# A change to a kernel

A Trainium2 kernel in Tile for eight cores. Each change is traced through the code before it is run; then its result is given, and at the end why.

## The inputs

From the reference program:

~~~python
kernel_name = 'mk_xattn_ffn_d1_seqx_r8_7d4d0a'
~~~

The reference program's inputs, by name, type and shape, before any split over the cores:

~~~text
x: bfloat16 [32, 128, 128]
ctx_1024: bfloat16 [32, 128, 128]
L0_xattn_W_qkv: bfloat16 [128, 3072]
L0_xattn_W_out: bfloat16 [1024, 128]
L0_xattn_b_out: bfloat16 [128]
L0_ffn_Wg: bfloat16 [16, 128]
L0_ffn_bg: bfloat16 [16]
L0_ffn_Wgu: bfloat16 [16, 128, 256]
L0_ffn_bgu: bfloat16 [16, 256]
L0_ffn_Wd: bfloat16 [16, 128, 128]
L0_ffn_bd: bfloat16 [16, 128]
~~~

## The kernel

This version passes the check below.

~~~python
import concourse.bass as bass
from concourse import mybir
F32 = mybir.dt.float32
BF = mybir.dt.bfloat16
FH = mybir.dt.float16
ACT = mybir.ActivationFunctionType
ALU = mybir.AluOpType
AX = mybir.AxisListType
B8 = ("core_a", "core_b", "hbm")
NB, NH, NE, T = 4, 16, 16, 512
def input_shard_spec():
    return {"x": (B8, None, None), "ctx_1024": (B8, None, None)}
def kernel(tc, ins, outs):
    nc = tc.nc
    x, ctx = ins["x"], ins["ctx_1024"]
    out = outs[0]
    with tc.sbuf_pool(name="const", bufs=1) as cp, tc.sbuf_pool(name="work", bufs=3) as wp, \
            tc.tile_pool(name="ps", bufs=1, space=bass.MemoryType.PSUM) as pp:
        def big():
            return pp.tile([128, 2, 512], F32, tag="big", name="big", bufs=2)
        def mid():
            return pp.tile([128, 2, 512], F32, tag="mid", name="mid", bufs=1)
        def small(dt=F32):
            return pp.tile([128, 512 if dt == F32 else 1024], dt, tag="small", name="small", bufs=1)
        x2p = pp.tile([128, NB, 128], F32, name="x2p")
        xt = cp.tile([128, NB, 128], BF, name="xt")
        ct = cp.tile([128, NB, 128], BF, name="ct")
        wqkv = cp.tile([128, 3072], BF, name="wqkv")
        wout = cp.tile([128, 8, 128], BF, name="wout")
        wgu = cp.tile([128, NE, 256], BF, name="wgu")
        wd = cp.tile([128, NE, 128], BF, name="wd")
        wg = cp.tile([16, 128], BF, name="wg")
        bgu = cp.tile([16, 256], BF, name="bgu")
        bd = cp.tile([16, 128], BF, name="bd")
        brow = cp.tile([1, 128 + 16], BF, name="brow")
        W = ins["L0_xattn_W_qkv"]
        nc.scalar.preload_act_table_set("natural_log_exp_and_others")
        nc.sync.dma_start(out=xt[:], in_=x[:, :, :].rearrange("b p d -> p b d"))
        nc.scalar.dma_start(out=ct[:], in_=ctx[:, :, :].rearrange("b p d -> p b d"))
        nc.sync.dma_start(out=wqkv[:, 0:1024], in_=W[:, 0:1024])
        nc.scalar.dma_start(out=wqkv[:, 1024:2048], in_=W[:, 1024:2048])
        nc.sync.dma_start(out=wqkv[:, 2048:3072], in_=W[:, 2048:3072])
        nc.sync.dma_start(out=wout[:], in_=ins["L0_xattn_W_out"][:, :].rearrange("(c p) d -> p c d", p=128))
        nc.sync.dma_start(out=wg[:], in_=ins["L0_ffn_Wg"][:, :])
        nc.sync.dma_start(out=bgu[:], in_=ins["L0_ffn_bgu"][:, :])
        nc.sync.dma_start(out=brow[:, 0:128], in_=ins["L0_xattn_b_out"][:].unsqueeze(0))
        nc.sync.dma_start(out=brow[:, 128:144], in_=ins["L0_ffn_bg"][:].unsqueeze(0))
        nc.sync.dma_start(out=bd[:], in_=ins["L0_ffn_bd"][:, :])
        nc.sync.dma_start(out=wgu[:], in_=ins["L0_ffn_Wgu"][:, :, :].rearrange("e h f -> h e f"))
        nc.sync.dma_start(out=wd[:], in_=ins["L0_ffn_Wd"][:, :, :].rearrange("e f h -> f e h"))
        idf = cp.tile([128, 128], F32, name="idf")
        idb = cp.tile([128, 128], BF, name="idb")
        idh = cp.tile([128, 128], FH, name="idh")
        ones = cp.tile([1, 128], BF, name="ones")
        epsr = cp.tile([128, 2], F32, name="epsr")
        v = cp.tile([128, NB, NH, 65], FH, name="v")
        sel = cp.tile([16, NE, 128], FH, name="sel")
        nc.vector.memset(epsr[:, 0:1], 1e-5)
        nc.vector.memset(epsr[:, 1:2], 11.914)
        nc.vector.memset(ones[:], 1.0)
        nc.gpsimd.memset(idf[:], 0.0)
        nc.gpsimd.affine_select(out=idf[:], in_=idf[:], pattern=[[-1, 128]], compare_op=ALU.not_equal,
                                fill=1.0, base=0, channel_multiplier=1)
        nc.vector.tensor_copy(idb[:], idf[:])
        nc.gpsimd.tensor_copy(idh[:], idf[:])
        nc.gpsimd.memset(v[:, :, :, 64:65], 1.0)
        nc.gpsimd.memset(sel[:], 0.0)
        nc.gpsimd.affine_select(out=sel[:], in_=sel[:], pattern=[[-1, NE], [0, 128]], compare_op=ALU.not_equal,
                                fill=1.0 / 1.702, base=0, channel_multiplier=1)
        rsall = cp.tile([128, 2, NB], F32, name="rsall")
        def layernorm(dst, src, bs, k):
            n = len(bs)
            st = wp.tile([128, NB, 6], F32, name="st")
            mv = wp.tile([128, NB, 2], F32, name="mv")
            lv = wp.tile([128, NB], F32, name="lv")
            for b in bs:
                nc.vector.bn_stats(out=st[:, b], in_=src[:, b])
            for b in bs:
                nc.vector.bn_aggr(out=mv[:, b], in_=st[:, b])
            s = slice(bs[0], bs[-1] + 1)
            nc.scalar.activation(lv[:, s], mv[:, s, 1], ACT.Ln, bias=epsr[:, 0:1])
            nc.scalar.activation(rsall[:, k, s], lv[:, s], ACT.Exp, scale=-0.5)
            for b in bs:
                nc.vector.tensor_scalar(out=dst[:, b], in0=src[:, b], scalar1=mv[:, b, 0:1], scalar2=rsall[:, k, b:b + 1],
                                        op0=ALU.subtract, op1=ALU.mult)
        xn = cp.tile([128, NB, 128], FH, name="xn")
        layernorm(xn, xt, [0, 1, 2, 3], 0)
        cT = cp.tile([128, T], BF, name="cT")
        xnT = cp.tile([128, T], FH, name="xnT")
        p = small(BF)
        for b in range(NB):
            nc.tensor.transpose(p[:, b * 128:(b + 1) * 128], ct[:, b], idb[:])
        nc.vector.tensor_copy(cT[:], p[:, 0:T])
        p = small(FH)
        for b in range(NB):
            nc.tensor.transpose(p[:, b * 128:(b + 1) * 128], xn[:, b], idh[:])
        nc.vector.tensor_copy(xnT[:], p[:, 0:T])
        qk = cp.tile([128, 8, 2, T], FH, name="qk")
        def proj_qk(j, eng):
            p = big()
            nc.tensor.matmul(p[:, 1], wqkv[:, 1024 + j * 128:1024 + (j + 1) * 128], cT[:], start=True, stop=True)
            nc.tensor.matmul(p[:, 0], wqkv[:, j * 128:(j + 1) * 128], xnT[:], start=True, stop=True)
            if eng:
                nc.scalar.copy(qk[:, j], p[:])
            else:
                nc.vector.tensor_copy(qk[:, j], p[:])
        def proj_v(b, eng):
            p = big()
            for i in range(2):
                nc.tensor.matmul(p[:, i], cT[:, b * 128:(b + 1) * 128], wqkv[:, 2048 + i * 512:2048 + (i + 1) * 512], start=True, stop=True)
            src = p[:].rearrange("p i (h d) -> p (i h) d", d=64)
            if eng:
                nc.scalar.copy(v[:, b, :, 0:64], src)
            else:
                nc.vector.tensor_copy(v[:, b, :, 0:64], src)
        rcall = cp.tile([128, NB, NH], F32, name="rcall")
        def attend(hf, b):
            bs = slice(b * 128, (b + 1) * 128)
            p = big()
            for i in range(8):
                r = slice((i % 2) * 64, (i % 2) * 64 + 64)
                j = hf * 4 + i // 2
                nc.tensor.matmul(p[:, i % 2, (i // 2) * 128:(i // 2 + 1) * 128], qk[r, j, 1, bs], qk[r, j, 0, bs], start=True, stop=True)
            e = wp.tile([128, 2, 4, 128], BF, name="e")
            nc.scalar.activation(e[:].rearrange("p a h q -> p a (h q)"), p[:], ACT.Exp, scale=0.125)
            po = mid()
            for i in range(8):
                h = hf * 8 + i
                nc.tensor.matmul(po[:, i // 4, (i % 4) * 65:(i % 4) * 65 + 65], e[:, i % 2, i // 2], v[:, b, h], start=True, stop=True)
            pv = po[:, :, 0:260].rearrange("p a (h d) -> p a h d", d=65)
            rc = rcall[:, b, hf * 8:hf * 8 + 8].rearrange("p (a h) -> p a h", a=2)
            nc.vector.reciprocal(rc, pv[:, :, :, 64])
            o = wp.tile([128, 2, 4, 64], FH, name="o")
            nc.vector.tensor_tensor(out=o[:], in0=pv[:, :, :, 0:64], in1=rc.unsqueeze(3).to_broadcast([128, 2, 4, 64]), op=ALU.mult)
            of = o[:].rearrange("p a h d -> p (a h d)")
            pt = small(FH)
            for j in range(4):
                nc.tensor.transpose(pt[:, j * 128:(j + 1) * 128], of[:, j * 128:(j + 1) * 128], idh[:])
            oT = wp.tile([128, 4, 128], FH, name="oT")
            nc.vector.tensor_copy(oT[:].rearrange("p j q -> p (j q)"), pt[:, 0:512])
            if hf == 0:
                nc.tensor.matmul(x2p[:, b], idb[:], xt[:, b], start=(b == 0), stop=False, skip_group_check=True)
                nc.tensor.matmul(x2p[:, b], ones[:], brow[:, 0:128], start=False, stop=False, skip_group_check=True)
            for j in range(4):
                nc.tensor.matmul(x2p[:, b], oT[:, j], wout[:, hf * 4 + j], start=False, stop=False, skip_group_check=True)
        for j in range(4):
            proj_qk(j, j % 2)
        for b in range(NB):
            proj_v(b, b % 2)
        for b in range(NB):
            attend(0, b)
            proj_qk(4 + b, 0)
        xn2 = cp.tile([128, NB, 128], FH, name="xn2")
        for b in range(NB):
            attend(1, b)
            layernorm(xn2, x2p, [b], 1)
        xn2T = cp.tile([128, T], FH, name="xn2T")
        p = small(FH)
        for b in range(NB):
            nc.tensor.transpose(p[:, b * 128:(b + 1) * 128], xn2[:, b], idh[:])
        nc.vector.tensor_copy(xn2T[:], p[:, 0:T])
        p = small(BF)
        nc.tensor.transpose(p[:, 0:16], wg[:], idb[0:16, 0:16])
        nc.tensor.transpose(p[:, 16:32], bgu[:, 0:256:2], idb[0:16, 0:16])
        nc.tensor.transpose(p[:, 32:48], bgu[:, 1:256:2], idb[0:16, 0:16])
        wgT = cp.tile([128, 16], BF, name="wgT")
        b7 = cp.tile([128, 16], F32, name="b7")
        bu1 = cp.tile([128, 16], F32, name="bu1")
        nc.vector.tensor_copy(wgT[:], p[:, 0:16])
        nc.vector.tensor_scalar(out=b7[:], in0=p[:, 16:32], scalar1=-1.0, scalar2=7.0, op0=ALU.mult, op1=ALU.add)
        nc.vector.tensor_scalar(out=bu1[:], in0=p[:, 32:48], scalar1=1.0, scalar2=None, op0=ALU.add)
        pl = small()
        plv = pl[:, 0:64].rearrange("p (b e) -> p b e", b=NB)
        for b in range(NB):
            nc.tensor.matmul(plv[:, b], xn2T[:, b * 128:(b + 1) * 128], wgT[:], start=True, stop=False)
            nc.tensor.matmul(plv[:, b], ones[:], brow[:, 128:144], start=False, stop=True)
        m8 = cp.tile([128, NB, 8], F32, name="m8")
        for b in range(NB):
            nc.vector.max(out=m8[:, b], in_=plv[:, b])
        lg = cp.tile([128, NB, 16], F32, name="lg")
        mk = cp.tile([128, NB, 16], F32, name="mk")
        s2 = cp.tile([128, NB], F32, name="s2")
        cw = cp.tile([128, NB, 16], FH, name="cw")
        nc.vector.tensor_tensor(out=lg[:], in0=plv, in1=m8[:, :, 0:1].to_broadcast([128, NB, 16]), op=ALU.subtract)
        nc.scalar.activation(lg[:], lg[:], ACT.Exp)
        nc.vector.tensor_tensor(out=mk[:], in0=plv, in1=m8[:, :, 1:2].to_broadcast([128, NB, 16]), op=ALU.is_ge)
        nc.vector.tensor_tensor(out=lg[:], in0=lg[:], in1=mk[:], op=ALU.mult)
        nc.vector.tensor_reduce(out=s2[:], in_=lg[:], axis=AX.X, op=ALU.add)
        nc.vector.reciprocal(s2[:], s2[:])
        nc.vector.tensor_tensor(out=cw[:], in0=lg[:], in1=s2[:].unsqueeze(2).to_broadcast([128, NB, 16]), op=ALU.mult)
        p = small(FH)
        for b in range(NB):
            nc.tensor.transpose(p[0:16, b * 128:(b + 1) * 128], cw[:, b], idh[:])
        cwT = cp.tile([16, T], FH, name="cwT")
        nc.vector.tensor_copy(cwT[:], p[0:16, 0:T])
        for b in range(NB):
            nc.tensor.matmul(x2p[:, b], cwT[:, b * 128:(b + 1) * 128], bd[:], start=False, stop=False, skip_group_check=True)
        x2f = x2p[:].rearrange("p b d -> p (b d)")
        pc = None
        for e in range(NE):
            pg = big()
            nc.tensor.matmul(pg[:, 0], wgu[:, e, 0:256:2], xn2T[:], start=True, stop=True)
            nc.tensor.matmul(pg[:, 1], wgu[:, e, 1:256:2], xn2T[:], start=True, stop=True)
            if e % 2 == 0:
                pc = mid()
                nc.tensor.matmul(pc[:, 0], sel[:, e], cwT[:], start=True, stop=True)
                nc.tensor.matmul(pc[:, 1], sel[:, e + 1], cwT[:], start=True, stop=True)
            r = wp.tile([128, T], F32, name="r")
            nc.scalar.activation(r[:], pg[:, 0], ACT.Relu, scale=-1.0, bias=b7[:, e:e + 1])
            s = wp.tile([128, T], BF, name="s")
            nc.scalar.activation(s[:], r[:], ACT.Silu, scale=-1.702, bias=epsr[:, 1:2])
            u = wp.tile([128, T], BF, name="u")
            nc.vector.tensor_scalar(out=u[:], in0=pg[:, 1], scalar1=bu1[:, e:e + 1], scalar2=8.0, op0=ALU.add, op1=ALU.min)
            uc = wp.tile([128, T], BF, name="uc")
            nc.vector.scalar_tensor_tensor(out=uc[:], in0=u[:], scalar=-6.0, in1=pc[:, e % 2], op0=ALU.max, op1=ALU.mult)
            h = wp.tile([128, T], BF, name="h")
            nc.gpsimd.tensor_tensor(out=h[:], in0=s[:], in1=uc[:], op=ALU.mult)
            for b in range(NB):
                nc.tensor.matmul(x2p[:, b], h[:, b * 128:(b + 1) * 128], wd[:, e], start=False, stop=(e == NE - 1),
                                 skip_group_check=True)
        mine = cp.tile([128, T], BF, name="mine")
        nc.vector.tensor_copy(mine[:], x2f)
        every = cp.tile([128, 8, T], BF, name="every")
        with tc.collective(replica_groups=[list(range(8))], shared_outs=[every[:]], sems=1) as cc:
            (recv,) = cc.sems
            cc.remote_dma_broadcast_einops(every[:], mine[:], remote_sem=recv, repeat="R p f -> S p R f")
            cc.wait_inc(recv, 16, acquire=[every[:]])
        for i in range(2):
            (nc.sync if i else nc.scalar).dma_start(out=out[i * 16:(i + 1) * 16].rearrange("rb p d -> p rb d"),
                                                   in_=every[:, i * 4:(i + 1) * 4].rearrange("p r (b d) -> p (r b) d", b=4))
~~~

## The check

Each version is built for the chip and then run in the instruction-level simulator with its race detector on. The run must end, and the outputs must be finite and agree with the reference within bounds. A version can fail by a data race, a semaphore race, a deadlock, NaN or inf, wrong values, a read of memory that it has not written, or a refusal by the build. The simulator fills memory that was never written with NaN and refuses most reads of bytes that still belong to an earlier tile. Tile gives a tile its slot at its first write; tiles of one tag take their slots in the order in which the code first writes them, while other ready work may be reordered; a deadlock over slots is found when the kernel is built.

## Change 1, to the kernel above

~~~diff
--- before.py
+++ after.py
@@ -1,230 +1,319 @@
 import concourse.bass as bass
 from concourse import mybir
+from concourse.dve_ops import TENSOR_ADD_SAT
 F32 = mybir.dt.float32
 BF = mybir.dt.bfloat16
 FH = mybir.dt.float16
 ACT = mybir.ActivationFunctionType
 ALU = mybir.AluOpType
 AX = mybir.AxisListType
+ENG = mybir.EngineType
 B8 = ("core_a", "core_b", "hbm")
 NB, NH, NE, T = 4, 16, 16, 512
+GMAX = 11.914 / (1.0 + 2.718281828459045 ** -11.914)
 def input_shard_spec():
     return {"x": (B8, None, None), "ctx_1024": (B8, None, None)}
 def kernel(tc, ins, outs):
     nc = tc.nc
     x, ctx = ins["x"], ins["ctx_1024"]
     out = outs[0]
+    V, S, P, G = nc.vector, nc.scalar, nc.tensor, nc.gpsimd
     with tc.sbuf_pool(name="const", bufs=1) as cp, tc.sbuf_pool(name="work", bufs=3) as wp, \
-            tc.tile_pool(name="ps", bufs=1, space=bass.MemoryType.PSUM) as pp:
-        def big():
-            return pp.tile([128, 2, 512], F32, tag="big", name="big", bufs=2)
-        def mid():
-            return pp.tile([128, 2, 512], F32, tag="mid", name="mid", bufs=1)
-        def small(dt=F32):
-            return pp.tile([128, 512 if dt == F32 else 1024], dt, tag="small", name="small", bufs=1)
+            tc.tile_pool(name="ps", bufs=1, space=bass.MemoryType.PSUM) as pp, \
+            tc.manual_schedule(engines={ENG.PE, ENG.Activation, ENG.DVE}):
+        def big(dt=F32):
+            return pp.tile([128, 2, 512 if dt == F32 else 1024], dt, tag="big", name="big", bufs=2)
         x2p = pp.tile([128, NB, 128], F32, name="x2p")
+        po = pp.tile([128, 2, 512], F32, name="po")
+        pt = pp.tile([128, 2, 512], FH, name="pt")
         xt = cp.tile([128, NB, 128], BF, name="xt")
         ct = cp.tile([128, NB, 128], BF, name="ct")
         wqkv = cp.tile([128, 3072], BF, name="wqkv")
         wout = cp.tile([128, 8, 128], BF, name="wout")
         wgu = cp.tile([128, NE, 256], BF, name="wgu")
         wd = cp.tile([128, NE, 128], BF, name="wd")
-        wg = cp.tile([16, 128], BF, name="wg")
-        bgu = cp.tile([16, 256], BF, name="bgu")
-        bd = cp.tile([16, 128], BF, name="bd")
-        brow = cp.tile([1, 128 + 16], BF, name="brow")
+        sm = cp.tile([16, 128 + 256], BF, name="sm")
+        bd = cp.tile([128, 128], BF, name="bd")
+        brow = cp.tile([128, 128 + 16], BF, name="brow")
         W = ins["L0_xattn_W_qkv"]
-        nc.scalar.preload_act_table_set("natural_log_exp_and_others")
+        S.preload_act_table_set("natural_log_exp_and_others")
+        idh = cp.tile([128, 128], FH, name="idh")
+        idb = cp.tile([128, 128], BF, name="idb")
+        one0 = cp.tile([128, 128], BF, name="one0")
+        epsr = cp.tile([128, 1], F32, name="epsr")
+        v = cp.tile([128, NB, NH, 65], FH, name="v")
+        sel = cp.tile([128, NE, 128], FH, name="sel")
+        cwT = cp.tile([128, T], FH, name="cwT")
+        wz = cp.tile([128, T], BF, name="wz")
+        V.memset(idh[:], 0.0)
+        V.memset(wz[:], 0.0)
+        V.memset(epsr[:], 1e-5)
+        V.memset(brow[:], 0.0)
+        V.memset(bd[:], 0.0)
+        V.memset(one0[:], 0.0)
+        V.memset(one0[0:1], 1.0)
         nc.sync.dma_start(out=xt[:], in_=x[:, :, :].rearrange("b p d -> p b d"))
-        nc.scalar.dma_start(out=ct[:], in_=ctx[:, :, :].rearrange("b p d -> p b d"))
+        S.dma_start(out=ct[:], in_=ctx[:, :, :].rearrange("b p d -> p b d"))
+        nc.sync.dma_start(out=wqkv[:, 1024:2048], in_=W[:, 1024:2048])
+        S.dma_start(out=wqkv[:, 2048:3072], in_=W[:, 2048:3072])
         nc.sync.dma_start(out=wqkv[:, 0:1024], in_=W[:, 0:1024])
-        nc.scalar.dma_start(out=wqkv[:, 1024:2048], in_=W[:, 1024:2048])
-        nc.sync.dma_start(out=wqkv[:, 2048:3072], in_=W[:, 2048:3072])
         nc.sync.dma_start(out=wout[:], in_=ins["L0_xattn_W_out"][:, :].rearrange("(c p) d -> p c d", p=128))
-        nc.sync.dma_start(out=wg[:], in_=ins["L0_ffn_Wg"][:, :])
-        nc.sync.dma_start(out=bgu[:], in_=ins["L0_ffn_bgu"][:, :])
-        nc.sync.dma_start(out=brow[:, 0:128], in_=ins["L0_xattn_b_out"][:].unsqueeze(0))
-        nc.sync.dma_start(out=brow[:, 128:144], in_=ins["L0_ffn_bg"][:].unsqueeze(0))
-        nc.sync.dma_start(out=bd[:], in_=ins["L0_ffn_bd"][:, :])
+        nc.sync.dma_start(out=sm[:, 0:128], in_=ins["L0_ffn_Wg"][:, :])
+        nc.sync.dma_start(out=sm[:, 128:384], in_=ins["L0_ffn_bgu"][:, :])
+        nc.sync.dma_start(out=brow[0:1, 0:128], in_=ins["L0_xattn_b_out"][:].unsqueeze(0))
+        nc.sync.dma_start(out=brow[0:1, 128:144], in_=ins["L0_ffn_bg"][:].unsqueeze(0))
+        nc.sync.dma_start(out=bd[0:16], in_=ins["L0_ffn_bd"][:, :])
         nc.sync.dma_start(out=wgu[:], in_=ins["L0_ffn_Wgu"][:, :, :].rearrange("e h f -> h e f"))
         nc.sync.dma_start(out=wd[:], in_=ins["L0_ffn_Wd"][:, :, :].rearrange("e f h -> f e h"))
-        idf = cp.tile([128, 128], F32, name="idf")
-        idb = cp.tile([128, 128], BF, name="idb")
-        idh = cp.tile([128, 128], FH, name="idh")
-        ones = cp.tile([1, 128], BF, name="ones")
-        epsr = cp.tile([128, 2], F32, name="epsr")
-        v = cp.tile([128, NB, NH, 65], FH, name="v")
-        sel = cp.tile([16, NE, 128], FH, name="sel")
-        nc.vector.memset(epsr[:, 0:1], 1e-5)
-        nc.vector.memset(epsr[:, 1:2], 11.914)
-        nc.vector.memset(ones[:], 1.0)
-        nc.gpsimd.memset(idf[:], 0.0)
-        nc.gpsimd.affine_select(out=idf[:], in_=idf[:], pattern=[[-1, 128]], compare_op=ALU.not_equal,
-                                fill=1.0, base=0, channel_multiplier=1)
-        nc.vector.tensor_copy(idb[:], idf[:])
-        nc.gpsimd.tensor_copy(idh[:], idf[:])
-        nc.gpsimd.memset(v[:, :, :, 64:65], 1.0)
-        nc.gpsimd.memset(sel[:], 0.0)
-        nc.gpsimd.affine_select(out=sel[:], in_=sel[:], pattern=[[-1, NE], [0, 128]], compare_op=ALU.not_equal,
-                                fill=1.0 / 1.702, base=0, channel_multiplier=1)
+        G.affine_select(out=idh[:], in_=idh[:], pattern=[[-1, 128]], compare_op=ALU.not_equal,
+                        fill=1.0, base=0, channel_multiplier=1)
+        V.tensor_copy(idb[:], idh[:])
+        G.memset(v[:, :, :, 64:65], 1.0)
+        G.memset(cwT[:], 0.0)
+        G.memset(sel[:], 0.0)
+        G.affine_select(out=sel[:], in_=sel[:], pattern=[[-1, NE], [0, 128]], compare_op=ALU.not_equal,
+                        fill=1.0 / 1.702, base=0, channel_multiplier=1)
+        optB = [e % 3 != 2 for e in range(NE)]
+        pw = big()
+        for i in range(9):
+            P.matmul(pw[:, i % 2], wz[:, 0:128], wz[:], start=True, stop=True)
         rsall = cp.tile([128, 2, NB], F32, name="rsall")
-        def layernorm(dst, src, bs, k):
-            n = len(bs)
+        mvall = cp.tile([128, 2, NB, 2], F32, name="mvall")
+        def ln_stats(src, bs, k):
             st = wp.tile([128, NB, 6], F32, name="st")
-            mv = wp.tile([128, NB, 2], F32, name="mv")
+            for b in bs:
+                V.bn_stats(out=st[:, b], in_=src[:, b])
+            for b in bs:
+                V.bn_aggr(out=mvall[:, k, b], in_=st[:, b])
+        def ln_rstd(bs, k):
+            s = slice(bs[0], bs[-1] + 1)
             lv = wp.tile([128, NB], F32, name="lv")
-            for b in bs:
-                nc.vector.bn_stats(out=st[:, b], in_=src[:, b])
-            for b in bs:
-                nc.vector.bn_aggr(out=mv[:, b], in_=st[:, b])
-            s = slice(bs[0], bs[-1] + 1)
-            nc.scalar.activation(lv[:, s], mv[:, s, 1], ACT.Ln, bias=epsr[:, 0:1])
-            nc.scalar.activation(rsall[:, k, s], lv[:, s], ACT.Exp, scale=-0.5)
-            for b in bs:
-                nc.vector.tensor_scalar(out=dst[:, b], in0=src[:, b], scalar1=mv[:, b, 0:1], scalar2=rsall[:, k, b:b + 1],
-                                        op0=ALU.subtract, op1=ALU.mult)
+            S.activation(lv[:, s], mvall[:, k, s, 1], ACT.Ln, bias=epsr[:])
+            S.activation(rsall[:, k, s], lv[:, s], ACT.Exp, scale=-0.5)
+        def ln_apply(dst, src, b, k, eng):
+            eng.tensor_scalar(out=dst[:, b], in0=src[:, b], scalar1=mvall[:, k, b, 0:1], scalar2=rsall[:, k, b:b + 1],
+                              op0=ALU.subtract, op1=ALU.mult)
         xn = cp.tile([128, NB, 128], FH, name="xn")
-        layernorm(xn, xt, [0, 1, 2, 3], 0)
         cT = cp.tile([128, T], BF, name="cT")
         xnT = cp.tile([128, T], FH, name="xnT")
-        p = small(BF)
-        for b in range(NB):
-            nc.tensor.transpose(p[:, b * 128:(b + 1) * 128], ct[:, b], idb[:])
-        nc.vector.tensor_copy(cT[:], p[:, 0:T])
-        p = small(FH)
-        for b in range(NB):
-            nc.tensor.transpose(p[:, b * 128:(b + 1) * 128], xn[:, b], idh[:])
-        nc.vector.tensor_copy(xnT[:], p[:, 0:T])
-        qk = cp.tile([128, 8, 2, T], FH, name="qk")
-        def proj_qk(j, eng):
+        kT = cp.tile([128, 8, T], FH, name="kT")
+        qT = cp.tile([128, 8, T], FH, name="qT")
+        def cp_to(eng, o, i):
+            if eng == "A":
+                S.copy(o, i)
+            else:
+                V.tensor_copy(o, i)
+        def proj(dst, base, rhs, j, eng):
             p = big()
-            nc.tensor.matmul(p[:, 1], wqkv[:, 1024 + j * 128:1024 + (j + 1) * 128], cT[:], start=True, stop=True)
-            nc.tensor.matmul(p[:, 0], wqkv[:, j * 128:(j + 1) * 128], xnT[:], start=True, stop=True)
-            if eng:
-                nc.scalar.copy(qk[:, j], p[:])
+            for i in range(2):
+                P.matmul(p[:, i], wqkv[:, base + (j + i) * 128:base + (j + i + 1) * 128], rhs[:], start=True, stop=True)
+            if len(eng) == 1:
+                cp_to(eng, dst[:, j:j + 2], p[:])
             else:
-                nc.vector.tensor_copy(qk[:, j], p[:])
+                for i in range(2):
+                    cp_to(eng[i], dst[:, j + i], p[:, i])
         def proj_v(b, eng):
             p = big()
             for i in range(2):
-                nc.tensor.matmul(p[:, i], cT[:, b * 128:(b + 1) * 128], wqkv[:, 2048 + i * 512:2048 + (i + 1) * 512], start=True, stop=True)
-            src = p[:].rearrange("p i (h d) -> p (i h) d", d=64)
-            if eng:
-                nc.scalar.copy(v[:, b, :, 0:64], src)
+                P.matmul(p[:, i], cT[:, b * 128:(b + 1) * 128], wqkv[:, 2048 + i * 512:2048 + (i + 1) * 512], start=True, stop=True)
+            if len(eng) == 1:
+                cp_to(eng, v[:, b, :, 0:64], p[:].rearrange("p i (h d) -> p (i h) d", d=64))
             else:
-                nc.vector.tensor_copy(v[:, b, :, 0:64], src)
+                for i in range(2):
+                    cp_to(eng[i], v[:, b, i * 8:i * 8 + 8, 0:64], p[:, i].rearrange("p (h d) -> p h d", d=64))
+        ln_stats(xt, [0, 1], 0)
+        ln_rstd([0, 1], 0)
+        ln_stats(xt, [2, 3], 0)
+        ln_rstd([2, 3], 0)
+        p = big(BF)
+        for b in range(NB):
+            P.transpose(p[:, 0, b * 128:(b + 1) * 128], ct[:, b], idb[:])
+        S.copy(cT[:], p[:, 0, 0:T])
+        ln_apply(xn, xt, 0, 0, V)
+        ln_apply(xn, xt, 1, 0, V)
+        ln_apply(xn, xt, 2, 0, G)
+        ln_apply(xn, xt, 3, 0, V)
+        proj(kT, 1024, cT, 0, "A")
+        p = big(FH)
+        for b in range(NB):
+            P.transpose(p[:, 0, b * 128:(b + 1) * 128], xn[:, b], idh[:])
+        V.tensor_copy(xnT[:], p[:, 0, 0:T])
+        proj(kT, 1024, cT, 2, "AV")
+        proj(qT, 0, xnT, 0, "VA")
+        proj(qT, 0, xnT, 2, "AV")
         rcall = cp.tile([128, NB, NH], F32, name="rcall")
-        def attend(hf, b):
+        pd, et, ot, oTt = {}, {}, {}, {}
+        pov = po[:, :, 0:260].rearrange("p a (h d) -> p a h d", d=65)
+        def rcv(n):
+            return rcall[:, n % 4, (n // 4) * 8:(n // 4) * 8 + 8].rearrange("p (a h) -> p a h", a=2)
+        def dots(n):
+            hf, b = divmod(n, 4)
             bs = slice(b * 128, (b + 1) * 128)
-            p = big()
+            pd[n] = big()
             for i in range(8):
                 r = slice((i % 2) * 64, (i % 2) * 64 + 64)
                 j = hf * 4 + i // 2
-                nc.tensor.matmul(p[:, i % 2, (i // 2) * 128:(i // 2 + 1) * 128], qk[r, j, 1, bs], qk[r, j, 0, bs], start=True, stop=True)
-            e = wp.tile([128, 2, 4, 128], BF, name="e")
-            nc.scalar.activation(e[:].rearrange("p a h q -> p a (h q)"), p[:], ACT.Exp, scale=0.125)
-            po = mid()
+                P.matmul(pd[n][:, i % 2, (i // 2) * 128:(i // 2 + 1) * 128], kT[r, j, bs], qT[r, j, bs], start=True, stop=True)
+        def expo(n):
+            et[n] = wp.tile([128, 2, 4, 128], BF, name="e")
+            S.activation(et[n][:].rearrange("p a h q -> p a (h q)"), pd[n][:], ACT.Exp, scale=0.125)
+        def av(n):
+            hf, b = divmod(n, 4)
             for i in range(8):
-                h = hf * 8 + i
-                nc.tensor.matmul(po[:, i // 4, (i % 4) * 65:(i % 4) * 65 + 65], e[:, i % 2, i // 2], v[:, b, h], start=True, stop=True)
-            pv = po[:, :, 0:260].rearrange("p a (h d) -> p a h d", d=65)
-            rc = rcall[:, b, hf * 8:hf * 8 + 8].rearrange("p (a h) -> p a h", a=2)
-            nc.vector.reciprocal(rc, pv[:, :, :, 64])
-            o = wp.tile([128, 2, 4, 64], FH, name="o")
-            nc.vector.tensor_tensor(out=o[:], in0=pv[:, :, :, 0:64], in1=rc.unsqueeze(3).to_broadcast([128, 2, 4, 64]), op=ALU.mult)
-            of = o[:].rearrange("p a h d -> p (a h d)")
-            pt = small(FH)
+                P.matmul(po[:, i // 4, (i % 4) * 65:(i % 4) * 65 + 65], et[n][:, i % 2, i // 2], v[:, b, hf * 8 + i], start=True, stop=True)
+        def rec(n):
+            V.reciprocal(rcv(n), pov[:, :, :, 64])
+        def norm(n):
+            ot[n] = wp.tile([128, 2, 4, 64], FH, name="o")
+            V.tensor_tensor(out=ot[n][:], in0=pov[:, :, :, 0:64], in1=rcv(n).unsqueeze(3).to_broadcast([128, 2, 4, 64]), op=ALU.mult)
+        def tr(n):
+            of = ot[n][:].rearrange("p a h d -> p (a h d)")
             for j in range(4):
-                nc.tensor.transpose(pt[:, j * 128:(j + 1) * 128], of[:, j * 128:(j + 1) * 128], idh[:])
-            oT = wp.tile([128, 4, 128], FH, name="oT")
-            nc.vector.tensor_copy(oT[:].rearrange("p j q -> p (j q)"), pt[:, 0:512])
-            if hf == 0:
-                nc.tensor.matmul(x2p[:, b], idb[:], xt[:, b], start=(b == 0), stop=False, skip_group_check=True)
-                nc.tensor.matmul(x2p[:, b], ones[:], brow[:, 0:128], start=False, stop=False, skip_group_check=True)
+                P.transpose(pt[:, n % 2, j * 128:(j + 1) * 128], of[:, j * 128:(j + 1) * 128], idh[:])
+        def oev(n, eng):
+            oTt[n] = wp.tile([128, 4, 128], FH, name="oT")
+            cp_to(eng, oTt[n][:].rearrange("p j q -> p (j q)"), pt[:, n % 2])
+        def outp(n):
+            hf, b = divmod(n, 4)
             for j in range(4):
-                nc.tensor.matmul(x2p[:, b], oT[:, j], wout[:, hf * 4 + j], start=False, stop=False, skip_group_check=True)
-        for j in range(4):
-            proj_qk(j, j % 2)
-        for b in range(NB):
-            proj_v(b, b % 2)
-        for b in range(NB):
-            attend(0, b)
-            proj_qk(4 + b, 0)
+                P.matmul(x2p[:, b], oTt[n][:, j], wout[:, hf * 4 + j], start=False, stop=False, skip_group_check=True)
         xn2 = cp.tile([128, NB, 128], FH, name="xn2")
-        for b in range(NB):
-            attend(1, b)
-            layernorm(xn2, x2p, [b], 1)
         xn2T = cp.tile([128, T], FH, name="xn2T")
-        p = small(FH)
-        for b in range(NB):
-            nc.tensor.transpose(p[:, b * 128:(b + 1) * 128], xn2[:, b], idh[:])
-        nc.vector.tensor_copy(xn2T[:], p[:, 0:T])
-        p = small(BF)
-        nc.tensor.transpose(p[:, 0:16], wg[:], idb[0:16, 0:16])
-        nc.tensor.transpose(p[:, 16:32], bgu[:, 0:256:2], idb[0:16, 0:16])
-        nc.tensor.transpose(p[:, 32:48], bgu[:, 1:256:2], idb[0:16, 0:16])
         wgT = cp.tile([128, 16], BF, name="wgT")
+        bs17 = cp.tile([128, 16], F32, name="bs17")
         b7 = cp.tile([128, 16], F32, name="b7")
         bu1 = cp.tile([128, 16], F32, name="bu1")
-        nc.vector.tensor_copy(wgT[:], p[:, 0:16])
-        nc.vector.tensor_scalar(out=b7[:], in0=p[:, 16:32], scalar1=-1.0, scalar2=7.0, op0=ALU.mult, op1=ALU.add)
-        nc.vector.tensor_scalar(out=bu1[:], in0=p[:, 32:48], scalar1=1.0, scalar2=None, op0=ALU.add)
-        pl = small()
-        plv = pl[:, 0:64].rearrange("p (b e) -> p b e", b=NB)
-        for b in range(NB):
-            nc.tensor.matmul(plv[:, b], xn2T[:, b * 128:(b + 1) * 128], wgT[:], start=True, stop=False)
-            nc.tensor.matmul(plv[:, b], ones[:], brow[:, 128:144], start=False, stop=True)
         m8 = cp.tile([128, NB, 8], F32, name="m8")
-        for b in range(NB):
-            nc.vector.max(out=m8[:, b], in_=plv[:, b])
+        mid = cp.tile([128, NB], F32, name="mid")
         lg = cp.tile([128, NB, 16], F32, name="lg")
         mk = cp.tile([128, NB, 16], F32, name="mk")
-        s2 = cp.tile([128, NB], F32, name="s2")
         cw = cp.tile([128, NB, 16], FH, name="cw")
-        nc.vector.tensor_tensor(out=lg[:], in0=plv, in1=m8[:, :, 0:1].to_broadcast([128, NB, 16]), op=ALU.subtract)
-        nc.scalar.activation(lg[:], lg[:], ACT.Exp)
-        nc.vector.tensor_tensor(out=mk[:], in0=plv, in1=m8[:, :, 1:2].to_broadcast([128, NB, 16]), op=ALU.is_ge)
-        nc.vector.tensor_tensor(out=lg[:], in0=lg[:], in1=mk[:], op=ALU.mult)
-        nc.vector.tensor_reduce(out=s2[:], in_=lg[:], axis=AX.X, op=ALU.add)
-        nc.vector.reciprocal(s2[:], s2[:])
-        nc.vector.tensor_tensor(out=cw[:], in0=lg[:], in1=s2[:].unsqueeze(2).to_broadcast([128, NB, 16]), op=ALU.mult)
-        p = small(FH)
+        plv = po[:, 0, 448:512].rearrange("p (b e) -> p b e", b=NB)
+        def prep():
+            pb = big(BF)
+            P.transpose(pb[:, 0, 0:16], sm[:, 0:128], idb[0:16, 0:16])
+            P.transpose(pb[:, 0, 16:32], sm[:, 128:384:2], idb[0:16, 0:16])
+            P.transpose(pb[:, 0, 32:48], sm[:, 129:384:2], idb[0:16, 0:16])
+            V.tensor_copy(wgT[:], pb[:, 0, 0:16])
+            V.tensor_scalar(out=bs17[:], in0=pb[:, 0, 16:32], scalar1=1.702, scalar2=None, op0=ALU.mult)
+            V.tensor_scalar(out=b7[:], in0=pb[:, 0, 32:48], scalar1=-1.0, scalar2=7.0, op0=ALU.mult, op1=ALU.add)
+            V.tensor_scalar(out=bu1[:], in0=pb[:, 0, 32:48], scalar1=1.0, scalar2=None, op0=ALU.add)
+        def x2init():
+            for b in range(NB):
+                P.matmul(x2p[:, b], idb[:], xt[:, b], start=(b == 0), stop=False, skip_group_check=True)
+                P.matmul(x2p[:, b], one0[:], brow[:, 0:128], start=False, stop=False, skip_group_check=True)
+        def xn2tr(b):
+            P.transpose(pt[:, b % 2, 0:128], xn2[:, b], idh[:])
+        def xn2ev(b):
+            V.tensor_copy(xn2T[:, b * 128:(b + 1) * 128], pt[:, b % 2, 0:128])
+        def logits(b):
+            P.matmul(plv[:, b], xn2T[:, b * 128:(b + 1) * 128], wgT[:], start=True, stop=False)
+            P.matmul(plv[:, b], one0[:], brow[:, 128:144], start=False, stop=True)
+        def route(b):
+            V.max(out=m8[:, b], in_=plv[:, b])
+            V.tensor_tensor(out=mid[:, b:b + 1], in0=m8[:, b, 0:1], in1=m8[:, b, 1:2], op=ALU.add)
+            V.tensor_scalar(out=mk[:, b], in0=plv[:, b], scalar1=m8[:, b, 1:2], scalar2=0.5, op0=ALU.is_ge, op1=ALU.mult)
+            V.tensor_scalar(out=lg[:, b], in0=plv[:, b], scalar1=2.0, scalar2=mid[:, b:b + 1], op0=ALU.mult, op1=ALU.subtract)
+        extra = {-2: [("v", 0, "VA"), ("v", 1, "AV")], -1: [("v", 2, "AV"), ("k", 4, "VA")],
+                 0: [("v", 3, "VA"), ("q", 4, "AV")], 1: [("k", 6, "VA"), ("q", 6, "AV")]}
+        for n in range(-2, 8):
+            if 4 <= n - 1:
+                outp(n - 1)
+                ln_stats(x2p, [n - 5], 1)
+            elif 0 <= n - 1:
+                outp(n - 1)
+            if n + 2 < 8:
+                dots(n + 2)
+                expo(n + 2)
+            if 4 <= n - 1:
+                ln_rstd([n - 5], 1)
+            for kind, j, eng in extra.get(n, []):
+                if kind == "v":
+                    proj_v(j, eng)
+                elif kind == "k":
+                    proj(kT, 1024, cT, j, eng)
+                else:
+                    proj(qT, 0, xnT, j, eng)
+            if 0 <= n + 1 < 8:
+                av(n + 1)
+                rec(n + 1)
+            if 0 <= n:
+                tr(n)
+                oev(n, "V" if n < 4 else "A")
+            if 0 <= n + 1 < 8:
+                norm(n + 1)
+            if n == 0:
+                x2init()
+                prep()
+            if 4 <= n - 1:
+                ln_apply(xn2, x2p, n - 5, 1, V)
+                xn2tr(n - 5)
+                xn2ev(n - 5)
+                logits(n - 5)
+                route(n - 5)
+        outp(7)
+        ln_stats(x2p, [3], 1)
+        ln_rstd([3], 1)
+        ln_apply(xn2, x2p, 3, 1, V)
+        S.preload_act_table_set("silu_and_others")
+        xn2tr(3)
+        xn2ev(3)
+        logits(3)
+        pgs, pcs, ht = {}, {}, {}
+        def gu(e):
+            pgs[e] = big()
+            P.matmul(pgs[e][:, 0], wgu[:, e, 0:256:2], xn2T[:], start=True, stop=True)
+            P.matmul(pgs[e][:, 1], wgu[:, e, 1:256:2], xn2T[:], start=True, stop=True)
+        gu(0)
+        gu(1)
+        route(3)
+        th = cp.tile([128, NB, 16], F32, name="th")
+        S.activation(th[:], lg[:], ACT.Tanh, scale=0.5)
+        V.scalar_tensor_tensor(out=cw[:], in0=th[:], scalar=1.0, in1=mk[:], op0=ALU.add, op1=ALU.mult)
         for b in range(NB):
-            nc.tensor.transpose(p[0:16, b * 128:(b + 1) * 128], cw[:, b], idh[:])
-        cwT = cp.tile([16, T], FH, name="cwT")
-        nc.vector.tensor_copy(cwT[:], p[0:16, 0:T])
+            P.transpose(pt[0:16, 0, b * 128:(b + 1) * 128], cw[:, b], idh[:])
+        V.tensor_copy(cwT[0:16], pt[0:16, 0])
+        def selmm(e):
+            P.matmul(po[:, e % 2], sel[:, e], cwT[:], start=True, stop=True)
+        def down(e):
+            for b in range(NB):
+                P.matmul(x2p[:, b], ht[e][:, b * 128:(b + 1) * 128], wd[:, e], start=False, stop=(e == NE - 1),
+                         skip_group_check=True)
+        selmm(0)
         for b in range(NB):
-            nc.tensor.matmul(x2p[:, b], cwT[:, b * 128:(b + 1) * 128], bd[:], start=False, stop=False, skip_group_check=True)
+            P.matmul(x2p[:, b], cwT[:, b * 128:(b + 1) * 128], bd[:], start=False, stop=False, skip_group_check=True)
+        selmm(1)
+        for e in range(NE):
+            pg = pgs[e]
+            s = wp.tile([128, T], BF, name="s")
+            S.activation(s[:], pg[:, 0], ACT.Silu, scale=1.702, bias=bs17[:, e:e + 1])
+            u = wp.tile([128, T], BF, name="u")
+            if optB[e]:
+                r = wp.tile([128, T], FH, name="r")
+                S.activation(r[:], pg[:, 1], ACT.Relu, scale=-1.0, bias=b7[:, e:e + 1])
+                V.tensor_scalar(out=r[:], in0=r[:], scalar1=8.0, scalar2=6.0, op0=ALU.subtract, op1=ALU.min)
+                V.tensor_scalar(out=u[:], in0=r[:], scalar1=-1.0, scalar2=None, op0=ALU.mult)
+            else:
+                V.custom_op(TENSOR_ADD_SAT, out=u[:], in0=pg[:, 1], in1=bu1[:, e:e + 1].to_broadcast([128, T]), s0=8.0, s1=-6.0)
+            sc = wp.tile([128, T], BF, name="sc")
+            V.scalar_tensor_tensor(out=sc[:], in0=s[:], scalar=GMAX, in1=po[:, e % 2], op0=ALU.min, op1=ALU.mult)
+            ht[e] = wp.tile([128, T], BF, name="h")
+            G.tensor_tensor(out=ht[e][:], in0=sc[:], in1=u[:], op=ALU.mult)
+            if e + 2 < NE:
+                gu(e + 2)
+                selmm(e + 2)
+            if e >= 1:
+                down(e - 1)
+        down(NE - 1)
+        mine = cp.tile([128, T], BF, name="mine")
         x2f = x2p[:].rearrange("p b d -> p (b d)")
-        pc = None
-        for e in range(NE):
-            pg = big()
-            nc.tensor.matmul(pg[:, 0], wgu[:, e, 0:256:2], xn2T[:], start=True, stop=True)
-            nc.tensor.matmul(pg[:, 1], wgu[:, e, 1:256:2], xn2T[:], start=True, stop=True)
-            if e % 2 == 0:
-                pc = mid()
-                nc.tensor.matmul(pc[:, 0], sel[:, e], cwT[:], start=True, stop=True)
-                nc.tensor.matmul(pc[:, 1], sel[:, e + 1], cwT[:], start=True, stop=True)
-            r = wp.tile([128, T], F32, name="r")
-            nc.scalar.activation(r[:], pg[:, 0], ACT.Relu, scale=-1.0, bias=b7[:, e:e + 1])
-            s = wp.tile([128, T], BF, name="s")
-            nc.scalar.activation(s[:], r[:], ACT.Silu, scale=-1.702, bias=epsr[:, 1:2])
-            u = wp.tile([128, T], BF, name="u")
-            nc.vector.tensor_scalar(out=u[:], in0=pg[:, 1], scalar1=bu1[:, e:e + 1], scalar2=8.0, op0=ALU.add, op1=ALU.min)
-            uc = wp.tile([128, T], BF, name="uc")
-            nc.vector.scalar_tensor_tensor(out=uc[:], in0=u[:], scalar=-6.0, in1=pc[:, e % 2], op0=ALU.max, op1=ALU.mult)
-            h = wp.tile([128, T], BF, name="h")
-            nc.gpsimd.tensor_tensor(out=h[:], in0=s[:], in1=uc[:], op=ALU.mult)
-            for b in range(NB):
-                nc.tensor.matmul(x2p[:, b], h[:, b * 128:(b + 1) * 128], wd[:, e], start=False, stop=(e == NE - 1),
-                                 skip_group_check=True)
-        mine = cp.tile([128, T], BF, name="mine")
-        nc.vector.tensor_copy(mine[:], x2f)
+        V.tensor_copy(mine[:, 0:256], x2f[:, 0:256])
+        S.copy(mine[:, 256:512], x2f[:, 256:512])
         every = cp.tile([128, 8, T], BF, name="every")
         with tc.collective(replica_groups=[list(range(8))], shared_outs=[every[:]], sems=1) as cc:
             (recv,) = cc.sems
             cc.remote_dma_broadcast_einops(every[:], mine[:], remote_sem=recv, repeat="R p f -> S p R f")
             cc.wait_inc(recv, 16, acquire=[every[:]])
         for i in range(2):
-            (nc.sync if i else nc.scalar).dma_start(out=out[i * 16:(i + 1) * 16].rearrange("rb p d -> p rb d"),
-                                                   in_=every[:, i * 4:(i + 1) * 4].rearrange("p r (b d) -> p (r b) d", b=4))
+            (nc.sync if i else S).dma_start(out=out[i * 16:(i + 1) * 16].rearrange("rb p d -> p rb d"),
+                                            in_=every[:, i * 4:(i + 1) * 4].rearrange("p r (b d) -> p (r b) d", b=4))
~~~

### Trace

1. The hunks in order.
 - Header: imports `TENSOR_ADD_SAT`; adds `GMAX`, engine aliases, and `tc.manual_schedule` over PE, Activation and DVE.
 - PSUM: tags `mid` and `small` go. `po` and `pt` become standing tiles, and `big` takes a dtype.
 - Constants: `sm` merges `wg` and `bgu`. `bd`, `brow`, `one0`, `sel` and `cwT` span 128 partitions, with zeros below the data. `idf` goes. `wz` feeds nine warm-up matmuls into a `big` tile.
 - LayerNorm: split into stats, rstd and apply, with one apply on GpSimd.
 - Projections: `qk` splits into `kT` and `qT`, with two tiles of one operand per `big`.
 - Attention: a software pipeline over n from -2 to 7. Logits live in `po[:, 0, 448:512]`.
 - Routing: tanh of half the logit difference.
 - Experts: a new clamp order, one of two `u` paths, and gate/up matmuls two experts ahead.
 - End: `mine` is written by two engines.

2. PSUM space. `x2p` is 4*128*4 = 2048 B, one bank. `po` is 2*512*4 = 4096 B, two banks. `pt` is 2*512*2 = 2048 B, one bank. `big` is 4096 B with two buffers, four banks; its 16-bit form, 2*1024*2, has the same size. The sum is 8 of 8 banks. No matmul output leaves a bank, since each `p[:, i]` is exactly one.

3. Are zero-padded operands written before use? `V.memset(brow[:], 0.0)` precedes the DMAs to `brow[0:1, ...]`, which fill columns 0:144. `V.memset(bd[:], 0.0)` precedes `bd[0:16]`. `one0` is zeroed and then row 0 set, so `one0.T @ brow` broadcasts row 0. `G.memset(cwT[:], 0.0)` precedes the write of `cwT[0:16]`. `sel` is zeroed, then its affine_select fills where partition equals e, so rows 16 to 127 stay zero. `idh` is zeroed by V and filled by G before `V.tensor_copy(idb[:], idh[:])`. These overlaps lie within tracked tiles, and no row remains NaN.

4. Is everything that `dots` and `av` read produced earlier in the fixed order? Before the loop `kT` 0..3 and `qT` 0..3 exist.
 - n=-2: dots(0), expo(0), v0, v1.
 - n=-1: dots(1), v2, `kT` 4,5, av(0), which needs v0.
 - n=0: dots(2), v3, `qT` 4,5, av(1), tr(0), x2init, prep.
 - n=1: outp(0), dots(3), `kT` 6,7, `qT` 6,7, av(2), which needs v2.
 - n=2: dots(4), which needs `kT` and `qT` 4..7, all present. av(3) needs v3, present.
 - n=7: outp(6), tr(7), oev(7); outp(7) follows the loop.
 Column 64 of `v` comes from the GpSimd memset, a tracked dependency.

5. Can fixed queue order and slots deadlock? It is enough that every slot reuse finds the old tile's last use earlier in the code. `big`: each `pd[n]` is read at once by expo, and every proj by its copies; `pb` is read inside prep. `gu(0)` and `gu(1)` fill both slots. `gu(2)` is written at e=0 after Silu and the `u` path read `pgs[0]`; `gu(15)` comes at e=13, after the reads of `pgs[13]`. `e` has three buffers: expo(n+2) reuses n-1, whose av ran in iteration n-2. `h` has three: `ht[3]` at e=3 reuses `ht[0]`, whose down ran at e=1. `oT` and `o` are each consumed within one iteration. All waits point backwards in the code, so in-order queues make no cycle; GpSimd is free but its inputs also come from earlier lines.

6. Could the logits in `po` be destroyed? At n=5, norm(6) is emitted first, then logits(0) writes `po[:, 0, 448:464]`. At n=6, av(7) writes columns 0:260 only. The PSUM page of the Trainium skill says `first_mm` clears bits over the bank, not data, so stored logits survive. Inside logits the start matmul and the bias matmul are adjacent on PE, so the second accumulates on set bits. Every av matmul is start=True, so cleared bits cost nothing. selmm(0) overwrites the whole bank only after `route(3)` has read `plv`, an overlap in the same tile.

7. Does `x2p` keep its accumulation? x2init starts with b=0, clears the bank, and b=1..3 overwrite where bits are clear. outp(0) follows at n=1. `ln_stats(x2p, [n - 5], 1)` follows outp(n-1), that is hf=1 for b=n-5: n=5 gives b=0, after outp(4). No other start lands in that bank.

8. `pt` is one bank with two halves. n=5: tr(5) and oev(5) use half 1, then xn2tr(0) uses half 0 columns 0:128, and xn2ev reads them. n=6: tr(6) rewrites half 0 fully, and oev(6) on ACT reads all 512. xn2tr(1) writes half 1 later. The cw transposes fill `pt[0:16, 0, 0:512]`, exactly what is copied. Each transpose has an even count at unit step.

9. Bank collisions? `S.copy(mine[:, 256:512], ...)` and the V copy both read the single bank of `x2p`. The PSUM page of the Trainium skill counts two engines reading one bank as a collision. Tile serializes any same-bank pair of two engines within a tensor, and manual order fixes queue order without visibly removing those semaphores. The split "AV" evacuations use different banks. dots sends rows 0:64 to bank 0 and rows 64:128 to bank 1, so row tiles do not share a bank; with K now 128 elsewhere, `x2p` sees one row tile.

10. Routing arithmetic. `lg = 2l - (m1+m2)`; for the top entry tanh(0.5(m1-m2))+1 times 0.5 is sigmoid(m1-m2), the two-way softmax. The second gets sigmoid(m2-m1), others get mask 0. All rows of `mk`, `lg` are written by four route calls before Tanh.

11. Expert arithmetic. `bs17` comes from the even columns (gate), so Silu gets 1.702(g+b); min with `GMAX` = silu(11.914) equals clamping g at 7, since negative inputs stay below it. `b7` now reads columns 32:48 (up bias): r = 7 - min(up,7); r-8 = -(1+min(up,7)); min 6, negated, gives max(1+min(up,7), -6). This matches the old -6..8 clamp. fp16 near 7 steps by about 0.004, similar to bf16 rounding.

12. The other path, e = 2, 5, 8, 11, 14, uses `custom_op(TENSOR_ADD_SAT, ... s0=8.0, s1=-6.0)`. Its body is not printed. By its name it adds `bu1` and saturates, upper bound first; the bounds match the other path. One PSUM input and one SBUF input is legal. Whether `silu_and_others` holds Tanh is not printed; the ScalarE page of the Trainium skill says a compiler pass loads a set before each activation that needs one.

13. Remaining operands. The GpSimd apply reads `xt`, `mvall` and `rsall`, all SBUF. The GpSimd multiply reads `sc` and `u`, SBUF. `sm[:, 129:384:2]` gives 128 columns and stays inside 384. The collective block is unchanged, and `mine` is fully written first.

14. Weighing. No fault closed against the version. The riskiest new access is the logits kept in `po[:, 0, 448:512]`, closed by av writing only `(i % 4) * 65 + 65` columns, at most 260, and by route(3) preceding selmm(0). What remains is the unseen custom op and manual scheduling. A pass is expected.

Verdict before the run: it passes the check (chance of passing: 80 in 100).

### Result

The version passed the check.

## Why change 1 passed

A near version read memory that it had not written, or went out of bounds:

~~~text
concourse.bass_interp.WorkerFailure: Worker process crashed during simulation: 1 (exit code 1), 2 (exit code 1), 3 (exit code 1), 4 (exit code 1), 5 (exit code 1), 6 (exit code 1), 7 (exit code 1), 8 (exit code 1)
Worker 1 raised RuntimeError: Attempt to read data for sbuf tensor kT_171 (id: 28) accessed memory that's uninitialized
(The other workers' errors are in this exception's `raised`, and on stderr.)
~~~

From that version to this one:

~~~diff
--- before.py
+++ after.py
@@ -215,6 +215,6 @@
             V.tensor_scalar(out=mk[:, b], in0=plv[:, b], scalar1=m8[:, b, 1:2], scalar2=0.5, op0=ALU.is_ge, op1=ALU.mult)
             V.tensor_scalar(out=lg[:, b], in0=plv[:, b], scalar1=2.0, scalar2=mid[:, b:b + 1], op0=ALU.mult, op1=ALU.subtract)
-        extra = {-2: [("v", 0, "VA")], -1: [("v", 1, "AV")], 0: [("v", 2, "AV"), ("k", 4, "VA")],
-                 1: [("v", 3, "VA"), ("q", 4, "AV")], 2: [("k", 6, "VA"), ("q", 6, "AV")]}
+        extra = {-2: [("v", 0, "VA"), ("v", 1, "AV")], -1: [("v", 2, "AV"), ("k", 4, "VA")],
+                 0: [("v", 3, "VA"), ("q", 4, "AV")], 1: [("k", 6, "VA"), ("q", 6, "AV")]}
         for n in range(-2, 8):
             if 4 <= n - 1:
~~~

The pipeline can break where attention blocks for the second half of the heads first read `kT` and `qT` slices 4 to 7. The loop runs two blocks ahead: at n=2 it calls `dots(n + 2)`, which is dots(4), with hf=1 and j from 4 to 7, so it reads `kT[r, j, bs]` and `qT[r, j, bs]` for all four slices. In each iteration `dots` stands before `for kind, j, eng in extra.get(n, [])`, so anything listed under key 2 is written after that read.

Here `extra` ends at key 1: `("k", 4, "VA")` at n=-1, `("q", 4, "AV")` at n=0, and `("k", 6, "VA"), ("q", 6, "AV")` at n=1. Each `proj` writes j and j+1, so all eight slices exist before n=2.

The near version kept `2: [("k", 6, "VA"), ("q", 6, "AV")]`. Slices 6 and 7 were then read at n=2 before their writers in the code, and a read placed first takes no dependency on a later write. The message names `kT_171` as uninitialized, which fits slice 6, likely its first such read. The rule, from the code and the message: a producer must stand before its consumer in program order.

The `v` blocks also hold: av(3) runs at n=2, and `("v", 3, "VA")` at n=0.

On a chip. No chip run of this version is shown, and a pass in the simulator leaves that open.

The trace in hindsight. Step 4 decided it: it walked n and set dots(4) at n=2 against the projections of n=1, the very edge the near version crosses. False words: step 9's "with K now 128 elsewhere", since prep transposes from 16 rows with `idb[0:16, 0:16]`; those go to a `big` tile, so its point about `x2p` stands. Step 5's "`oT` and `o` are each consumed within one iteration" is false: norm(n+1) writes `o`, read by tr in the next iteration, and oev(n) writes `oT`, read by outp one iteration later; three buffers cover both. Step 12 rested on an unprinted op and table set, step 9 on unseen semaphores; the pass settles the op and the semaphores for the simulator only.

To carry over. When a loop is software-pipelined with a table of extra work per trip, list for each trip the slices its look-ahead reads and check that they were written before the loop, or by the table in an earlier trip or earlier in the same trip's code.
